# A change to a kernel

A Trainium2 kernel in raw Bass. Each change is traced through the code before it is run; then its result is given, and at the end why.

## The inputs

From the reference program:

~~~python
kernel_name = 'mk_adaln_ffn_d2_seqx_r2_d96e78'
~~~

The reference program's inputs, by name, type and shape:

~~~text
x: float32 [32, 128, 2048]
cond_128: float32 [32, 128]
fside_S_0: float32 [128]
L0_cond_weight: float32 [128, 32, 9]
L0_cond_c_weight: float32 [128, 128]
L0_ffn_gate: float32 [8, 16]
L0_ffn_kernel: float32 [2048, 2048]
L0_ffn_bias: float32 [2048]
L0_ffn_lora_A: float32 [16, 32, 2048]
L0_ffn_lora_B: float32 [16, 2048, 32]
L0_ffn_lora_A_shared: float32 [32, 2048]
L0_ffn_lora_B_shared: float32 [2048, 32]
L1_cond_W0: float32 [128, 128]
L1_cond_b0: float32 [128]
L1_cond_W1: float32 [128, 128]
L1_cond_b1: float32 [128]
L1_cond_W2: float32 [128, 8]
L1_cond_b2: float32 [8]
L1_cond_weight: float32 [8, 128, 128, 1]
L1_cond_bias_k: float32 [8, 128]
L1_ffn_Wq: float32 [64, 2048]
L1_ffn_Wr: float32 [48, 64]
L1_ffn_aux_keys: float32 [512, 64]
L1_ffn_aux_values: float32 [512, 2048]
L1_ffn_Wvd: float32 [128, 2048]
L1_ffn_Wvu: float32 [2048, 128]
L1_ffn_Wu1: float32 [512, 2048]
L1_ffn_bu1: float32 [512]
L1_ffn_Wu2: float32 [1, 512]
L1_ffn_bu2: float32 [1]
L1_ffn_gate_w1: float32 []
L1_ffn_gate_bias: float32 []
L1_ffn_log_rel: float32 [512]
~~~

## The kernel

This version passes the check below. Parts that the changes do not touch are left out, as marked.

~~~python
from contextlib import ExitStack
import concourse.bass as bass
from concourse import mybir
P = 128
N, C, L = 32, 128, 2048
TAPS, PAD, GROUPS = 9, 4, 4
GC = C // GROUPS
PH = P // GC
M = L // PH
MC = M // P
KC = L // P
B, SPB = 8, N // 8
NL, R = 16, 32
NJ = NL * R // P
HALF = L // 2
NE = 8
BOT, RD, NS, VB, UH = 64, 48, 512, 128, 512
TAU_LOW, TAU_HIGH, EARLY_EXIT = 0.5, 2.0, 0.05
STEPS = 8
GSTEPS, GHALF = 10, 6
FAR = -3.0e38
BANK = 512
F32 = mybir.dt.float32
F32R = mybir.dt.float32r
ALU = mybir.AluOpType
ACT = mybir.ActivationFunctionType
AX_X = mybir.AxisListType.X
class Places:
    def __init__(self, nc, ctx, stage):
        self.nc, self.ctx, self.stage = nc, ctx, stage
    def sb(self, name, shape, dt=F32):
        return self.ctx.enter_context(self.nc.sbuf_tensor(f"{self.stage}_{name}", shape, dt))
    def split(self, name, shape):
        offset = -(-self.nc.sbuf_base // 32) * 32
        low = self.sb(name, shape, F32R)
        return self.nc.alloc_sbuf_tensor_at(f"{self.stage}_{name}_raw", shape, F32, offset=offset), low
    def sem(self, name):
        return self.ctx.enter_context(self.nc.semaphore(f"{self.stage}_{name}"))
def load_taps(sp, a, taps, taps_in):
# ... lines 40 to 49 left out
def prologue(nc, ps, a, scr, taps, xb, crow_bc):
    PIECE = 4 * BANK
    with ExitStack() as ctx:
        at = Places(nc, ctx, "pro")
# ... lines 54 to 67 left out
        G = at.sb("G", [P, NJ, B * R])
# ... lines 69 to 96 left out
        x_in = [at.sem(f"x_in{i}") for i in range(2)]
# ... lines 98 to 166 left out
        def _(pool):
            pool.memset(ident[:, :], 0.0).then_inc(id0, 1)
            pool.wait_ge(id0, 1)
            pool.affine_select(out=ident[:, :], in_=ident[:, :], compare_op=ALU.not_equal, fill=1.0,
                               base=0, pattern=[[-1, P]], channel_multiplier=1).then_inc(id1, 1)
        @block.scalar
        def _(act):
            act.wait_ge(mlp_mm, 1)
            act.activation(h1[:, :], ps[0][:, 0:N], ACT.Gelu, bias=b0[:, 0:1]).then_inc(mlp_act, 1)
            act.wait_ge(mlp_mm, 2)
            act.activation(h2[:, :], ps[1][:, 0:N], ACT.Gelu, bias=b1[:, 0:1]).then_inc(mlp_act, 1)
            act.wait_ge(soft, 3)
            act.activation(ex[:, :], lg[:, :], ACT.Exp, bias=nmx[:, 0:1]).then_inc(soft_act, 1)
# ... lines 180 to 284 left out
def kernel_chunks(a, half):
    rows = a["kernel"].rearrange("(c m q) d -> c q m d", m=P, q=PH)
    return rows[:, :, :, half * HALF:(half + 1) * HALF]
def convolve(nc, ps, a, scr, khi, klo, taps, xb, crow_bc):
    BODY = 2 * SPB
    AHEAD = SPB
    with ExitStack() as ctx:
        at = Places(nc, ctx, "conv")
        ct = [at.sb(f"ct{i}", [P, KC, C]) for i in range(2)]
        la = [at.sb(f"la{i}", [P, KC, 2 * R]) for i in range(2)]
        axs = [at.sb(f"axs{i}", [2 * R, P]) for i in range(2)]
        kst = [at.sb(f"kst{i}", [P, HALF]) for i in range(2)]
        k_in = [at.sem(f"k_in{i}") for i in range(2)]
        k_hi, k_lo = at.sem("k_hi"), at.sem("k_lo")
        x_in = [at.sem(f"x_in{i}") for i in range(2)]
# ... lines 300 to 308 left out
        def _(sp):
            with sp.Fori(1, N // 2) as i:
                for u in range(2):
                    sp.wait_ge(conv_mm, MC * (2 * i + u - 1))
                    load_x(sp, a, xb, x_in, 2 * i + u, u)
            for i in range(2):
                sp.wait_ge(ct_st[i], 16 + 16 * N // 2)
                sp.wait_ge(ax_st[i], 16 + 16 * N // 2)
        @block.gpsimd
        def _(pool):
            kern = kernel_chunks(a, 0)
            with pool.Fori(0, B // 2) as i:
                for u in range(2):
                    pool.wait_ge(ax_mm, SPB * (2 * i + u - 1) + AHEAD)
                    pool.dma_start(la[u][:, :, :], scr["la"][2 * i + u]).then_inc(la_in[u], 16)
                    for v in range(2):
                        pool.wait_ge(k_lo, PH * i + 2 * u + v + 1)
                        pool.dma_start(kst[v][:, :], kern[i, 2 * u + v]).then_inc(k_in[v], 16)
        @block.tensor
        def _(pe):
            pe.sem_inc(ax_mm, AHEAD)
            for i in range(2):
                pe.sem_inc(x_in[i], 16)
            with pe.Fori(0, N // BODY) as i:
                for u in range(BODY):
                    n = BODY * i + u
                    pe.wait_ge(x_in[u % 2], 16 * (BODY // 2 * i + u // 2 + 1))
                    for mc in range(MC):
                        pe.wait_ge(conv_out, MC * n + mc + 1)
                        for g in range(GROUPS):
                            for s in range(3):
                                mm = pe.matmul(ps[mc][:, g * P:(g + 1) * P],
                                               xb[u % 2][:, g, P * mc + s:P * (mc + 1) + s],
                                               taps[:, s, g, :], start=(s == 0), stop=(s == 2))
                        mm.then_inc(conv_mm, 1)
                    if u % SPB == 0:
                        pe.wait_ge(la_in[u // SPB], 16 * (i + 1))
                    pe.wait_ge(ax_out, n + 1)
                    for kc in range(KC):
                        if kc % PH == 0:
                            pe.wait_ge(conv_out, MC + MC * n + kc // PH + 1)
                        mm = pe.matmul(ps[4 + u % 2][0:2 * R, 0:P], la[u // SPB][:, kc, :], ct[u % 2][:, kc, :],
                                       start=(kc == 0), stop=(kc == KC - 1))
                    mm.then_inc(ax_mm, 1)
        @block.vector
        def _(dve):
            dve.sem_inc(conv_out, MC)
            dve.sem_inc(k_lo, 2)
            with dve.Fori(0, N // BODY) as i:
                for u in range(BODY):
                    n = BODY * i + u
                    ctx_row = crow_bc[:, n, :].rearrange("p (g o) -> p g o", g=GROUPS)
                    ctx_row = ctx_row.unsqueeze(2).to_broadcast([P, GROUPS, PH, GC])
                    dve.wait_ge(ax_mm, n - 1 + AHEAD)
                    dve.wait_ge(ct_st[u % 2], 16 * (BODY // 2 * i + u // 2 + 1))
                    for mc in range(MC):
                        dve.wait_ge(conv_mm, MC * n + mc + 1)
                        dst = ct[u % 2][:, PH * mc:PH * (mc + 1), :].rearrange("p q (g o) -> p g q o", g=GROUPS)
                        src = ps[mc][:, :].rearrange("p (g q o) -> p g q o", g=GROUPS, q=PH)
                        dve.tensor_tensor(dst, src, ctx_row, ALU.add).then_inc(conv_out, 1)
                    if u % 2:
                        v = u // 2
                        kc = PH * i + v
                        dve.wait_ge(k_in[v % 2], 16 * (2 * i + v // 2 + 1))
                        dve.tensor_scalar(khi[:, kc, :], kst[v % 2][:, :], 1.0, None, ALU.mult).then_inc(k_hi, 1)
                        dve.wait_ge(k_hi, kc + 1)
                        dve.tensor_tensor(klo[:, kc, :], kst[v % 2][:, :], khi[:, kc, :].bitcast(F32),
                                          ALU.subtract).then_inc(k_lo, 1)
        @block.scalar
        def _(act):
            act.sem_inc(ax_out, 2)
            for i in range(2):
                act.sem_inc(ct_st[i], 16)
                act.sem_inc(ax_st[i], 16)
            with act.Fori(0, N // 2) as i:
                for u in range(2):
                    n = 2 * i + u
                    act.wait_ge(conv_out, MC + MC * (n + 1))
                    act.dma_start(scr["ct"][n], ct[u][:, :, :].rearrange("p k c -> p (k c)")).then_inc(ct_st[u], 16)
                    act.wait_ge(ax_mm, n + 1 + AHEAD)
                    act.wait_ge(ax_st[u], 16 * (i + 1))
                    act.activation(axs[u][:, :], ps[4 + u][0:2 * R, 0:P], ACT.Copy).then_inc(ax_out, 1)
                    act.wait_ge(ax_out, 2 + n + 1)
                    act.dma_start(scr["ax"][n], axs[u][:, :]).then_inc(ax_st[u], 16)
def project(nc, ps, a, scr, khi, klo, st_all):
    KR = 2 * R + 1
    QK = KC // 4
    with ExitStack() as ctx:
        at = Places(nc, ctx, "proj")
        kst = [at.sb(f"kst{i}", [P, HALF]) for i in range(2)]
        craw = [at.sb(f"craw{i}", [P, KC, C]) for i in range(2)]
        chi = at.sb("chi", [P, KC, C], F32R)
        clo = at.sb("clo", [P, KC, C], F32R)
        yo = [at.sb(f"yo{i}", [P, HALF]) for i in range(2)]
        zo = [at.sb(f"zo{i}", [P, HALF]) for i in range(2)]
        ag = [at.sb(f"ag{i}", [P, C]) for i in range(2)]
        zb = [at.sb(f"zb{i}", [P, 1]) for i in range(2)]
        st = at.sb("st", [P, 2, 6])
        axr = [at.sb(f"axr{i}", [KR, P]) for i in range(2)]
        axh = [at.sb(f"axh{i}", [KR, P], F32R) for i in range(2)]
        axl = [at.sb(f"axl{i}", [KR, P], F32R) for i in range(2)]
        braw = at.sb("braw", [KR, HALF])
        bhi = at.sb("bhi", [KR, HALF], F32R)
        blo = at.sb("blo", [KR, HALF], F32R)
        k_in = [at.sem(f"k_in{i}") for i in range(2)]
        k_hi, k_lo = at.sem("k_hi"), at.sem("k_lo")
        c_in = [at.sem(f"c_in{i}") for i in range(2)]
        x_in = [at.sem(f"x_in{i}") for i in range(2)]
        ag_in = [at.sem(f"ag_in{i}") for i in range(2)]
        ax_in = [at.sem(f"ax_in{i}") for i in range(2)]
        b_in = at.sem("b_in")
        one = at.sem("one")
        c_hi, c_lo = at.sem("c_hi"), at.sem("c_lo")
        ax_hi, ax_lo = at.sem("ax_hi"), at.sem("ax_lo")
        b_hi, b_lo = at.sem("b_hi"), at.sem("b_lo")
        c_used = at.sem("c_used")
        lora_mm = at.sem("lora_mm")
        y_out = at.sem("y_out")
# ... lines 427 to 430 left out
        z_st = [at.sem(f"z_st{i}") for i in range(2)]
        yz_st = [at.sem(f"yz_st{i}") for i in range(2)]
        block = ctx.enter_context(nc.Block())
        def turn_of(half, b, u):
            return N * half + SPB * b + u, N // 2 * half + SPB // 2 * b + u // 2
        def after(half, b, u):
            if u + 1 < SPB:
                return half, b, u + 1
            if isinstance(b, int) and b == B - 1:
                return half + 1, 0, 0
            return half, b + 1, 0
        def before(half, b, u):
            if u:
                return half, b, u - 1
            if isinstance(b, int) and b == 0:
                return half - 1, B - 1, SPB - 1
            return half, b - 1, SPB - 1
        def bodies(eng, body):
            for half in range(2):
                body(half, 0)
                with eng.Fori(1, B - 1) as b:
                    body(half, b)
                body(half, B - 1)
        @block.sync
        def _(sp):
            def load(half, b, u):
                t, t2 = turn_of(half, b, u)
                n = SPB * b + u
                first = half == 0 and isinstance(b, int) and b == 0 and u < 2
                if not first:
                    sp.wait_ge(y_out, 2 + t - 1)
                sp.dma_start(craw[u % 2][:, :, :].rearrange("p k c -> p (k c)"), scr["ct"][n]).then_inc(c_in[u % 2], 16)
                sp.dma_start(axr[u % 2][0:2 * R, :], scr["ax"][n]).then_inc(ax_in[u % 2], 16)
                if not first:
                    sp.wait_ge(yz_st[u % 2], 16 * (t2 + 1))
                sp.dma_start(yo[u % 2][:, :], a["x"][n, :, half * HALF:(half + 1) * HALF]).then_inc(x_in[u % 2], 16)
                sp.dma_start(ag[u % 2][:, :], scr["agg"][n].rearrange("(i o) -> i o", o=C)).then_inc(ag_in[u % 2], 16)
                sp.dma_start(zb[u % 2][:, :], scr["aggb"][n].unsqueeze(1)).then_inc(ag_in[u % 2], 16)
            def body(half, b):
                for u in range(SPB):
                    load(half, b, u)
            bodies(sp, body)
            for i in range(2):
                sp.wait_ge(yz_st[i], 16 + 16 * N)
                sp.wait_ge(z_st[i], 16 + 16 * N)
        @block.gpsimd
        def _(pool):
            def load_b(half, b):
                pool.wait_ge(b_lo, B * half + b + 1)
                cols = slice(half * HALF, (half + 1) * HALF)
                pool.dma_start(braw[0:R, :], scr["lb"][b][:, cols]).then_inc(b_in, 16)
                pool.dma_start(braw[R:2 * R, :], a["lbS"][:, cols]).then_inc(b_in, 16)
                pool.dma_start(braw[2 * R:KR, :], a["ffn_bias"][:, cols]).then_inc(b_in, 16)
            with pool.Fori(0, B) as b:
                load_b(0, b)
            load_b(1, 0)
            kern = kernel_chunks(a, 1)
            for kc in range(KC):
                if kc >= 2:
                    pool.wait_ge(k_lo, kc - 1)
                pool.dma_start(kst[kc % 2][:, :], kern[kc // PH, kc % PH]).then_inc(k_in[kc % 2], 16)
            with pool.Fori(1, B) as b:
                load_b(1, b)
        def kernel_high(act, j):
            for kc in range(QK * j, QK * (j + 1)):
                act.wait_ge(k_in[kc % 2], 16 * (kc // 2 + 1))
                act.wait_ge(c_used, 4 + 4 * (N - 1) + j + 1)
                act.activation(khi[:, kc, :], kst[kc % 2][:, :], ACT.Copy).then_inc(k_hi, 1)
        def kernel_low(dve, j):
            for kc in range(QK * j, QK * (j + 1)):
                dve.wait_ge(k_hi, kc + 1)
                dve.tensor_tensor(klo[:, kc, :], kst[kc % 2][:, :], khi[:, kc, :].bitcast(F32),
                                  ALU.subtract).then_inc(k_lo, 1)
        def high(act, half, b, u, j):
            t, t2 = turn_of(half, b, u)
            if j == 0:
                act.wait_ge(c_in[u % 2], 16 * (t2 + 1))
            act.wait_ge(c_used, 4 * t + j + 1)
            act.activation(chi[:, QK * j:QK * (j + 1), :], craw[u % 2][:, QK * j:QK * (j + 1), :],
                           ACT.Copy).then_inc(c_hi, 1)
            if j == 1:
                act.wait_ge(ax_in[u % 2], 16 * (t2 + 1))
                act.wait_ge(lora_mm, t + 1)
                act.activation(axh[u % 2][:, :], axr[u % 2][:, :], ACT.Copy).then_inc(ax_hi, 1)
                if u == 0:
                    act.wait_ge(b_in, 48 * (B * half + b + 1))
                    act.wait_ge(lora_mm, 2 + t)
                    act.activation(bhi[:, :], braw[:, :], ACT.Copy).then_inc(b_hi, 1)
        def low(dve, half, b, u, j):
            t, t2 = turn_of(half, b, u)
            s = slice(QK * j, QK * (j + 1))
            dve.wait_ge(c_hi, 4 * t + j + 1)
            dve.tensor_tensor(clo[:, s, :], craw[u % 2][:, s, :], chi[:, s, :].bitcast(F32),
                              ALU.subtract).then_inc(c_lo, 1)
            if j == 1:
                dve.wait_ge(ax_hi, t + 1)
                dve.tensor_tensor(axl[u % 2][:, :], axr[u % 2][:, :], axh[u % 2][:, :].bitcast(F32),
                                  ALU.subtract).then_inc(ax_lo, 1)
                if u == 0:
                    dve.wait_ge(b_hi, B * half + b + 1)
                    dve.tensor_tensor(blo[:, :], braw[:, :], bhi[:, :].bitcast(F32),
                                      ALU.subtract).then_inc(b_lo, 1)
        def y_sum(dve, half, b, u):
            t, t2 = turn_of(half, b, u)
            dve.wait_ge(c_used, 4 + 4 * (t + 1))
            dve.wait_ge(x_in[u % 2], 16 * (t2 + 1))
            for h in range(2):
                s = slice(h * BANK, (h + 1) * BANK)
                add = dve.tensor_tensor(yo[u % 2][:, s], ps[2 * (u % 2) + h][:, :], yo[u % 2][:, s], ALU.add)
            add.then_inc(y_out, 1)
# ... lines 541 to 552 left out
        def z_use(dve, half, b, u):
            t, t2 = turn_of(half, b, u)
            dve.wait_ge(z_out, 1 + t + 1)
            for h in range(2):
                dve.bn_stats(st[:, h, :], zo[u % 2][:, h * BANK:(h + 1) * BANK]).then_inc(stats, 1)
            dve.tensor_tensor(yo[u % 2][:, :], yo[u % 2][:, :], zo[u % 2][:, :], ALU.add).then_inc(yz_out, 1)
            dve.wait_ge(stats, 2 * (t + 1))
            dve.tensor_scalar(st_all[:, SPB * b + u, 12 * half:12 * (half + 1)],
                              st[:, :, :].rearrange("p h s -> p (h s)"), 1.0, None, ALU.mult).then_inc(kept, 1)
            dve.wait_ge(kept, t + 1)
# ... lines 563 to 573 left out
        def _(act):
            for i in range(2):
                act.sem_inc(z_st[i], 16)
                act.sem_inc(yz_st[i], 16)
            act.sem_inc(z_out, 1)
            act.wait_ge(one, 2)
            for j in range(4):
                high(act, 0, 0, 0, j)
            def body(half, b):
                for u in range(SPB):
                    first, last, seam = edges(half, b, u)
                    for j in range(4):
                        if seam:
                            kernel_high(act, j)
                        if not last:
                            high(act, *after(half, b, u), j)
                        if j == 0 and not first:
                            z_copy(act, *before(half, b, u))
                        if j == 1 and not first:
                            yz_store(act, *before(half, b, u))
            bodies(act, body)
            z_copy(act, 1, B - 1, SPB - 1)
            yz_store(act, 1, B - 1, SPB - 1)
        @block.vector
        def _(dve):
            for i in range(2):
                dve.memset(axr[i][2 * R:KR, :], 1.0).then_inc(one, 1)
            dve.sem_inc(y_out, 2)
            dve.sem_inc(b_lo, 1)
            dve.sem_inc(yz_out, 2)
            for j in range(4):
                low(dve, 0, 0, 0, j)
            def body(half, b):
                for u in range(SPB):
                    first, last, seam = edges(half, b, u)
                    for j in range(4):
                        if j == 2 and not first:
                            z_use(dve, *before(half, b, u))
                        if j == 3:
                            y_sum(dve, half, b, u)
                        if seam:
                            kernel_low(dve, j)
                        if not last:
                            low(dve, *after(half, b, u), j)
            bodies(dve, body)
            z_use(dve, 1, B - 1, SPB - 1)
        @block.tensor
        def _(pe):
            pe.sem_inc(c_used, 4)
            pe.sem_inc(lora_mm, 2)
            def z_of(half, b, u):
                t, t2 = turn_of(half, b, u)
                pe.wait_ge(ag_in[u % 2], 32 * (t2 + 1))
                pe.wait_ge(z_out, t + 1)
                pe.wait_ge(y_out, 2 + t + 1)
                for h in range(2):
                    mm = pe.matmul(ps[4 + h][:, :], ag[u % 2][:, :], yo[u % 2][:, h * BANK:(h + 1) * BANK],
                                   start=True, stop=True)
                mm.then_inc(z_mm, 1)
            def turn(half, b, u):
                t, t2 = turn_of(half, b, u)
                first, last, seam = edges(half, b, u)
                out = [ps[2 * (u % 2) + h] for h in range(2)]
                pe.wait_ge(y_out, t + 1)
                for j in range(4):
                    if half == 1 and isinstance(b, int) and b == 0 and u == 0:
                        pe.wait_ge(k_lo, QK * (j + 1))
                    pe.wait_ge(c_lo, 4 * t + j + 1)
                    for kc in range(QK * j, QK * (j + 1)):
                        for lhs, parts in ((chi, (khi, klo)), (clo, (khi,))):
                            for h in range(2):
                                for rhs in parts:
                                    mm = pe.matmul(out[h][:, :], lhs[:, kc, :],
                                                   rhs[:, kc, h * BANK:(h + 1) * BANK],
                                                   start=(kc == 0 and lhs is chi and rhs is khi),
                                                   stop=(kc == KC - 1 and lhs is clo))
                    mm.then_inc(c_used, 1)
                    if j == 0 and not first:
                        z_of(*before(half, b, u))
                    if j == 1:
                        pe.wait_ge(ax_lo, t + 1)
                        pe.wait_ge(b_lo, B * half + b + 2)
                        for lhs, parts in ((axh[u % 2], (bhi, blo)), (axl[u % 2], (bhi,))):
                            for h in range(2):
                                for rhs in parts:
                                    mm = pe.matmul(out[h][:, :], lhs[:, :], rhs[:, h * BANK:(h + 1) * BANK],
                                                   start=False, stop=False)
                        mm.then_inc(lora_mm, 1)
            def body(half, b):
                for u in range(SPB):
                    turn(half, b, u)
            bodies(pe, body)
            z_of(1, B - 1, SPB - 1)
def attend(nc, ps, a, scr, st_all, out):
    T4 = KC // 4
    HW = (UH + BOT) // 2
    t_ps, o_ps, u_ps, s_ps, a_ps = ps[0:2], ps[2:4], ps[4:6], ps[6], ps[7]
    Q, RQ = slice(0, P), slice(P, 2 * P)
    with ExitStack() as ctx:
        at = Places(nc, ctx, "att")
        ident = at.sb("ident", [P, P])
        wh = at.sb("wh", [P, KC, UH + BOT], F32R)
        wraw, wl = at.split("wl", [P, KC, UH + BOT])
        vh = at.sb("vh", [P, L], F32R)
        vraw, vl = at.split("vl", [P, L])
        vp = at.sb("vp", [P, NS // P, VB])
        keysT = at.sb("keysT", [BOT, NS])
        wrT = at.sb("wrT", [BOT, P])
# ... lines 682 to 686 left out
        half = at.sb("half", [P, 3])
# ... lines 688 to 691 left out
        mean = at.sb("mean", [P, 1])
        rmean = at.sb("rmean", [P, 1])
        nv = at.sb("nv", [P, N])
        z = [at.sb(f"z{i}", [P, L]) for i in range(2)]
        yz = [at.sb(f"yz{i}", [P, L]) for i in range(2)]
        zh = at.sb("zh", [P, KC, P], F32R)
        zl = at.sb("zl", [P, KC, P], F32R)
        q = at.sb("q", [P, P])
        qT = at.sb("qT", [BOT, P])
        rqT = at.sb("rqT", [RD, P])
# ... lines 702 to 716 left out
        rh = at.sb("rh", [P, P], F32R)
        rl = at.sb("rl", [P, P], F32R)
        id0, id1, small_in, wr0, q0 = (at.sem(s) for s in ("id0", "id1", "small_in", "wr0", "q0"))
        w_in = [at.sem(f"w_in{t}") for t in range(KC // 2)]
        w_hi, w_lo, v_in, v_hi, v_lo = (at.sem(s) for s in ("w_hi", "w_lo", "v_in", "v_hi", "v_lo"))
        var_ok, log_ok, tot_ok, mean_ok, half_ok = (at.sem(s) for s in ("var_ok", "log_ok", "tot_ok", "mean_ok", "half_ok"))
        z_in = [at.sem(f"z_in{i}") for i in range(2)]
        yz_in = [at.sem(f"yz_in{i}") for i in range(2)]
# ... lines 725 to 735 left out
        block = ctx.enter_context(nc.Block())
        @block.sync
        def _(sp):
            sp.dma_start(z[0][:, :], scr["z"][0]).then_inc(z_in[0], 16)
            for t in range(KC // 2):
                sp.dma_start(wraw[:, 2 * t:2 * t + 2, :], a["wuq"][2 * t * P:2 * (t + 1) * P, :]
                             .rearrange("(k p) n -> p k n", p=P)).then_inc(w_in[t], 16)
            sp.dma_start(z[1][:, :], scr["z"][1]).then_inc(z_in[1], 16)
            sp.dma_start(vraw[:, :], a["wvuT"]).then_inc(v_in, 16)
            with sp.Fori(1, N // 2) as i:
                for u in range(2):
                    n = 2 * i + u
                    sp.wait_ge(t_mm, 4 * (n - 1))
                    sp.dma_start(z[u][:, :], scr["z"][n]).then_inc(z_in[u], 16)
            for i in range(2):
                sp.wait_ge(o_st[i], 16 + 16 * N // 2)
        @block.gpsimd
        def _(pool):
            pool.memset(ident[:, :], 0.0).then_inc(id0, 1)
            pool.wait_ge(id0, 1)
            pool.affine_select(out=ident[:, :], in_=ident[:, :], compare_op=ALU.not_equal, fill=1.0,
                               base=0, pattern=[[-1, P]], channel_multiplier=1).then_inc(id1, 1)
            small = [(bu1[:, :], a["bu1"].to_broadcast([P, UH])),
                     (wu2[:, :], a["wu2"].to_broadcast([P, UH]))]
            small += [(cst[:, k:k + 1], a[name].to_broadcast([P, 1]))
                      for k, name in enumerate(("bu2", "gate_w1", "gate_bias"))]
            small += [(keysT[:, :], a["keysT"]), (rkT[:, :], scr["rkT"]),
                      (lrel[:, :], a["log_rel"].to_broadcast([P, NS])),
                      (vp[:, :, :].rearrange("p c v -> p (c v)"), scr["vp"])]
            for dst, src in small:
                pool.dma_start(dst, src).then_inc(small_in, 16)
            pool.wait_ge(wr0, 1)
            pool.dma_start(wrT[:, 0:RD], a["wrT"]).then_inc(small_in, 16)
            pool.wait_ge(log_ok, 1)
            pool.partition_all_reduce(total[:, :], lsum[:, :], P, bass.bass_isa.ReduceOp.add).then_inc(tot_ok, 1)
            for u in range(2):
                pool.dma_start(yz[u][:, :], scr["yz"][u]).then_inc(yz_in[u], 16)
            with pool.Fori(1, N // 2) as i:
                for u in range(2):
                    pool.wait_ge(o_st[u], 16 * (i + 1))
                    pool.dma_start(yz[u][:, :], scr["yz"][2 * i + u]).then_inc(yz_in[u], 16)
        @block.tensor
        def _(pe):
            pe.wait_ge(id1, 1)
            def turn(n, i, u, j, first=False):
                if j == 0:
                    pe.wait_ge(z_in[u], 16 * (i + 1))
                if not (first and j < 2):
                    pe.wait_ge(z_lo, 4 * n + j - 1)
                for k in range(4):
                    mm = pe.transpose(t_ps[j % 2][:, k * P:(k + 1) * P],
                                      z[u][:, (4 * j + k) * P:(4 * j + k + 1) * P], ident[:, :])
                mm.then_inc(t_mm, 1)
            def heads(n, j, first):
                if j == 0 and not first:
                    pe.wait_ge(u_add, n)
                pe.wait_ge(z_lo, 4 * n + j + 1)
                if first:
                    pe.wait_ge(w_lo, 2 * (j + 1))
                for k in range(T4 * j, T4 * (j + 1)):
                    for lhs, parts in ((zh, (wh, wl)), (zl, (wh,))):
                        for w in parts:
# ... lines 798 to 874 left out
        def _(act):
# ... lines 876 to 878 left out
            def high(n, j, first=False):
                act.wait_ge(t_mm, 4 * n + j + 1)
                if not first:
                    act.wait_ge(u_mm, 4 * (n - 1) + j + 1)
                act.activation(zh[:, T4 * j:T4 * (j + 1), :],
                               t_ps[j % 2][:, :].rearrange("p (k c) -> p k c", c=P), ACT.Copy).then_inc(z_hi, 1)
# ... lines 885 to 930 left out
                gate_2(n)
            high(0, 0, first=True)
            high(0, 1, first=True)
            for t in range(KC // 2):
                s = slice(2 * t, 2 * t + 2)
                act.wait_ge(w_in[t], 16)
                act.activation(wh[:, s, :], wraw[:, s, :], ACT.Copy).then_inc(w_hi, 1)
                if t in (4, 6):
                    high(0, t // 2, first=True)
            act.wait_ge(var_ok, N)
            act.activation(logv[:, :], mv[:, :, 1], ACT.Ln, bias=1.0, accum_out=lsum[:, :]).then_inc(log_ok, 1)
            act.wait_ge(v_in, 16)
# ... lines 943 to 951 left out
        def _(dve):
# ... lines 953 to 956 left out
            def low(n, j):
                dve.wait_ge(z_hi, 4 * n + j + 1)
                s = slice(T4 * j, T4 * (j + 1))
                dve.tensor_tensor(zl[:, s, :], t_ps[j % 2][:, :].rearrange("p (k c) -> p k c", c=P),
                                  zh[:, s, :].bitcast(F32), ALU.subtract).then_inc(z_lo, 1)
# ... lines 962 to 1045 left out
                gate_end(n)
            low(0, 0)
            low(0, 1)
            for t in range(KC // 2):
                dve.wait_ge(w_hi, t + 1)
                s = slice(2 * t, 2 * t + 2)
                dve.tensor_tensor(wl[:, s, :], wraw[:, s, :], wh[:, s, :].bitcast(F32), ALU.subtract).then_inc(w_lo, 1)
                if t in (4, 6):
                    low(0, t // 2)
            for n in range(N):
                dve.bn_aggr(mv[:, n, :], st_all[:, n, :]).then_inc(var_ok, 1)
            dve.wait_ge(small_in, 16 * 10)
# ... lines 1058 to 1073 left out
def program(nc, a, out):
    def dram(name, shape):
        return nc.dram_tensor(name, shape, F32, kind="Internal").ap()
    scr = {
        "crow": dram("scr_crow", (N, C)), "aggb": dram("scr_aggb", (N, C)),
        "agg": dram("scr_agg", (N, C * C)), "la": dram("scr_la", (B, P, KC, 2 * R)),
        "lb": dram("scr_lb", (B, R, L)), "ct": dram("scr_ct", (N, P, KC * C)),
        "vp": dram("scr_vp", (P, NS // P * VB)), "rkT": dram("scr_rkT", (RD, NS)),
        "ax": dram("scr_ax", (N, 2 * R, P)), "z": dram("scr_z", (N, C, L)), "yz": dram("scr_yz", (N, C, L)),
    }
    with ExitStack() as ctx:
        ps = [ctx.enter_context(nc.psum_tensor(f"bank{i}", [P, BANK], F32)) for i in range(8)]
        st_all = ctx.enter_context(nc.sbuf_tensor("st_all", [P, N, 24], F32))
        with ExitStack() as kctx:
            with ExitStack() as cctx:
                taps = cctx.enter_context(nc.sbuf_tensor("taps", [P, 3, GROUPS, PH * GC], F32))
                xb = [cctx.enter_context(nc.sbuf_tensor(f"xb{i}", [P, GROUPS, M + 2], F32)) for i in range(2)]
                crow_bc = cctx.enter_context(nc.sbuf_tensor("crow_bc", [P, N, C], F32))
                prologue(nc, ps, a, scr, taps, xb, crow_bc)
                khi = kctx.enter_context(nc.sbuf_tensor("khi", [P, KC, HALF], F32R, side="right"))
                klo = kctx.enter_context(nc.sbuf_tensor("klo", [P, KC, HALF], F32R, side="right"))
                convolve(nc, ps, a, scr, khi, klo, taps, xb, crow_bc)
            project(nc, ps, a, scr, khi, klo, st_all)
        attend(nc, ps, a, scr, st_all, out)
def kernel(**inputs):
    import numpy as np
    import concourse.bacc as bacc
    from concourse.bass_utils import run_bass_kernel_spmd
    x = np.asarray(inputs["x"])
# ... lines 1103 to 1136 left out
    for name, w in laid.items():
        w = np.ascontiguousarray(w)
        arrays[f"in_{name}"] = w
        a[name] = nc.dram_tensor(f"in_{name}", w.shape, mybir.dt.from_np(w.dtype), kind="ExternalInput").ap()
    out = nc.dram_tensor("out", (N, C, L), F32, kind="ExternalOutput").ap()
# ... lines 1142 to 1145 left out
~~~

## The check

Each version is built for the chip and then run in the instruction-level simulator with its race detector on. The run must end, and the outputs must be finite and agree with the reference within bounds. A version can fail by a data race, a semaphore race, a deadlock, NaN or inf, wrong values, a read of memory that it has not written, or a refusal by the build. The simulator fills memory that was never written with NaN and refuses most reads of bytes that still belong to an earlier tile. The race detector takes semaphore waits and drains, with what follows from them, as order. Queue order serves between TensorE's matmuls and transposes, except in the row-tile case below; on another engine it does not order a compute instruction's write after an earlier compute instruction's read, whatever the distance. It also counts as data races, when nothing orders them, two engines on one PSUM bank and 32-partition quadrant, reads included; two matmuls from different row tiles of one tiling mode into one bank and quadrant; and two Pool instructions in which different Q7 cores both read or both write the same 16 partitions, the cores being counted from each operand's start partition. A wait on an engine's compute instruction covers its earlier compute instructions. Most reads of SBUF or PSUM bytes last written under another tensor's name are refused, padding included.

## Change 1, to the kernel above

~~~diff
--- before.py
+++ after.py
@@ -1,4 +1,5 @@
 from contextlib import ExitStack
+import numpy as np
 import concourse.bass as bass
 from concourse import mybir
 P = 128
@@ -30,10 +31,6 @@
         self.nc, self.ctx, self.stage = nc, ctx, stage
     def sb(self, name, shape, dt=F32):
         return self.ctx.enter_context(self.nc.sbuf_tensor(f"{self.stage}_{name}", shape, dt))
-    def split(self, name, shape):
-        offset = -(-self.nc.sbuf_base // 32) * 32
-        low = self.sb(name, shape, F32R)
-        return self.nc.alloc_sbuf_tensor_at(f"{self.stage}_{name}_raw", shape, F32, offset=offset), low
     def sem(self, name):
         return self.ctx.enter_context(self.nc.semaphore(f"{self.stage}_{name}"))
 def load_taps(sp, a, taps, taps_in):
@@ -285,7 +282,7 @@
 def kernel_chunks(a, half):
     rows = a["kernel"].rearrange("(c m q) d -> c q m d", m=P, q=PH)
     return rows[:, :, :, half * HALF:(half + 1) * HALF]
-def convolve(nc, ps, a, scr, khi, klo, taps, xb, crow_bc):
+def convolve(nc, ps, a, scr, khi, klo, kraw, taps, xb, crow_bc):
     BODY = 2 * SPB
     AHEAD = SPB
     with ExitStack() as ctx:
@@ -293,7 +290,6 @@
         ct = [at.sb(f"ct{i}", [P, KC, C]) for i in range(2)]
         la = [at.sb(f"la{i}", [P, KC, 2 * R]) for i in range(2)]
         axs = [at.sb(f"axs{i}", [2 * R, P]) for i in range(2)]
-        kst = [at.sb(f"kst{i}", [P, HALF]) for i in range(2)]
         k_in = [at.sem(f"k_in{i}") for i in range(2)]
         k_hi, k_lo = at.sem("k_hi"), at.sem("k_lo")
         x_in = [at.sem(f"x_in{i}") for i in range(2)]
@@ -323,7 +319,7 @@
                     pool.dma_start(la[u][:, :, :], scr["la"][2 * i + u]).then_inc(la_in[u], 16)
                     for v in range(2):
                         pool.wait_ge(k_lo, PH * i + 2 * u + v + 1)
-                        pool.dma_start(kst[v][:, :], kern[i, 2 * u + v]).then_inc(k_in[v], 16)
+                        pool.dma_start(kraw[:, PH * i + 2 * u + v, :], kern[i, 2 * u + v]).then_inc(k_in[v], 16)
         @block.tensor
         def _(pe):
             pe.sem_inc(ax_mm, AHEAD)
@@ -370,9 +366,9 @@
                         v = u // 2
                         kc = PH * i + v
                         dve.wait_ge(k_in[v % 2], 16 * (2 * i + v // 2 + 1))
-                        dve.tensor_scalar(khi[:, kc, :], kst[v % 2][:, :], 1.0, None, ALU.mult).then_inc(k_hi, 1)
+                        dve.tensor_scalar(khi[:, kc, :], kraw[:, kc, :], 1.0, None, ALU.mult).then_inc(k_hi, 1)
                         dve.wait_ge(k_hi, kc + 1)
-                        dve.tensor_tensor(klo[:, kc, :], kst[v % 2][:, :], khi[:, kc, :].bitcast(F32),
+                        dve.tensor_tensor(klo[:, kc, :], kraw[:, kc, :], khi[:, kc, :].bitcast(F32),
                                           ALU.subtract).then_inc(k_lo, 1)
         @block.scalar
         def _(act):
@@ -390,13 +386,12 @@
                     act.activation(axs[u][:, :], ps[4 + u][0:2 * R, 0:P], ACT.Copy).then_inc(ax_out, 1)
                     act.wait_ge(ax_out, 2 + n + 1)
                     act.dma_start(scr["ax"][n], axs[u][:, :]).then_inc(ax_st[u], 16)
-def project(nc, ps, a, scr, khi, klo, st_all):
-    KR = 2 * R + 1
+def project(nc, ps, a, scr, khi, klo, kraw, st_all, raw, wh, wl, wraw):
+    AR = 2 * R
     QK = KC // 4
     with ExitStack() as ctx:
         at = Places(nc, ctx, "proj")
-        kst = [at.sb(f"kst{i}", [P, HALF]) for i in range(2)]
-        craw = [at.sb(f"craw{i}", [P, KC, C]) for i in range(2)]
+        craw = [raw[i][:, :].rearrange("p (k c) -> p k c", c=C) for i in range(2)]
         chi = at.sb("chi", [P, KC, C], F32R)
         clo = at.sb("clo", [P, KC, C], F32R)
         yo = [at.sb(f"yo{i}", [P, HALF]) for i in range(2)]
@@ -404,20 +399,22 @@
         ag = [at.sb(f"ag{i}", [P, C]) for i in range(2)]
         zb = [at.sb(f"zb{i}", [P, 1]) for i in range(2)]
         st = at.sb("st", [P, 2, 6])
-        axr = [at.sb(f"axr{i}", [KR, P]) for i in range(2)]
-        axh = [at.sb(f"axh{i}", [KR, P], F32R) for i in range(2)]
-        axl = [at.sb(f"axl{i}", [KR, P], F32R) for i in range(2)]
-        braw = at.sb("braw", [KR, HALF])
-        bhi = at.sb("bhi", [KR, HALF], F32R)
-        blo = at.sb("blo", [KR, HALF], F32R)
-        k_in = [at.sem(f"k_in{i}") for i in range(2)]
+        axr = [at.sb(f"axr{i}", [P, P]) for i in range(2)]
+        axp = [at.sb(f"axp{i}", [P, P], F32R) for i in range(2)]
+        braw = at.sb("braw", [P, HALF])
+        bhi = at.sb("bhi", [P, HALF], F32R)
+        blo = at.sb("blo", [P, HALF], F32R)
+        bias = at.sb("bias", [P, HALF])
+        k_in = [at.sem(f"k_in{t}") for t in range(KC // 2)]
         k_hi, k_lo = at.sem("k_hi"), at.sem("k_lo")
+        w_in = [at.sem(f"w_in{t}") for t in range(KC // 2)]
+        w_hi, w_lo, z0_in = at.sem("w_hi"), at.sem("w_lo"), at.sem("z0_in")
+        bias_in, biased = at.sem("bias_in"), at.sem("biased")
         c_in = [at.sem(f"c_in{i}") for i in range(2)]
         x_in = [at.sem(f"x_in{i}") for i in range(2)]
         ag_in = [at.sem(f"ag_in{i}") for i in range(2)]
         ax_in = [at.sem(f"ax_in{i}") for i in range(2)]
         b_in = at.sem("b_in")
-        one = at.sem("one")
         c_hi, c_lo = at.sem("c_hi"), at.sem("c_lo")
         ax_hi, ax_lo = at.sem("ax_hi"), at.sem("ax_lo")
         b_hi, b_lo = at.sem("b_hi"), at.sem("b_lo")
@@ -445,6 +442,8 @@
             if isinstance(b, int) and b == 0:
                 return half - 1, B - 1, SPB - 1
             return half, b - 1, SPB - 1
+        def weights_after(t):
+            return (2 * (t + 1) * (UH + BOT) - 1) // (QK * HALF)
         def bodies(eng, body):
             for half in range(2):
                 body(half, 0)
@@ -460,7 +459,8 @@
                 if not first:
                     sp.wait_ge(y_out, 2 + t - 1)
                 sp.dma_start(craw[u % 2][:, :, :].rearrange("p k c -> p (k c)"), scr["ct"][n]).then_inc(c_in[u % 2], 16)
-                sp.dma_start(axr[u % 2][0:2 * R, :], scr["ax"][n]).then_inc(ax_in[u % 2], 16)
+                for i in range(2):
+                    sp.dma_start(axr[u % 2][i * AR:(i + 1) * AR, :], scr["ax"][n]).then_inc(ax_in[u % 2], 16)
                 if not first:
                     sp.wait_ge(yz_st[u % 2], 16 * (t2 + 1))
                 sp.dma_start(yo[u % 2][:, :], a["x"][n, :, half * HALF:(half + 1) * HALF]).then_inc(x_in[u % 2], 16)
@@ -470,6 +470,10 @@
                 for u in range(SPB):
                     load(half, b, u)
             bodies(sp, body)
+            sp.wait_ge(y_out, 2 + 2 * N - 1)
+            sp.wait_ge(z_st[0], 16 + 16 * (N // 2 + 1))
+            sp.dma_start(raw[0][:, :], scr["z"][0]).then_inc(z0_in, 16)
+            sp.wait_ge(z0_in, 16)
             for i in range(2):
                 sp.wait_ge(yz_st[i], 16 + 16 * N)
                 sp.wait_ge(z_st[i], 16 + 16 * N)
@@ -478,28 +482,54 @@
             def load_b(half, b):
                 pool.wait_ge(b_lo, B * half + b + 1)
                 cols = slice(half * HALF, (half + 1) * HALF)
-                pool.dma_start(braw[0:R, :], scr["lb"][b][:, cols]).then_inc(b_in, 16)
-                pool.dma_start(braw[R:2 * R, :], a["lbS"][:, cols]).then_inc(b_in, 16)
-                pool.dma_start(braw[2 * R:KR, :], a["ffn_bias"][:, cols]).then_inc(b_in, 16)
+                for i in range(2):
+                    pool.dma_start(braw[i * AR:i * AR + R, :], scr["lb"][b][:, cols]).then_inc(b_in, 16)
+                    pool.dma_start(braw[i * AR + R:(i + 1) * AR, :], a["lbS"][:, cols]).then_inc(b_in, 16)
+            def load_bias(half):
+                pool.dma_start(bias[:, :], a["ffn_bias"][:, half * HALF:(half + 1) * HALF]
+                               .to_broadcast([P, HALF])).then_inc(bias_in, 16)
+            load_bias(0)
             with pool.Fori(0, B) as b:
                 load_b(0, b)
             load_b(1, 0)
             kern = kernel_chunks(a, 1)
-            for kc in range(KC):
-                if kc >= 2:
-                    pool.wait_ge(k_lo, kc - 1)
-                pool.dma_start(kst[kc % 2][:, :], kern[kc // PH, kc % PH]).then_inc(k_in[kc % 2], 16)
+            for t in range(KC // 2):
+                if t % 2 == 0:
+                    pool.wait_ge(c_used, 4 + 4 * (N - 1) + t // 2 + 1)
+                mc, q = divmod(2 * t, PH)
+                pool.dma_start(kraw[:, 2 * t:2 * t + 2, :],
+                               kern[mc, q:q + 2].rearrange("q m d -> m q d")).then_inc(k_in[t], 16)
+                if t == 0:
+                    pool.wait_ge(biased, N)
+                    load_bias(1)
             with pool.Fori(1, B) as b:
                 load_b(1, b)
+            for t in range(KC // 2):
+                pool.wait_ge(c_used, 4 + 4 * (2 * N - 1) + weights_after(t) + 1)
+                pool.dma_start(wraw[:, 2 * t:2 * t + 2, :], a["wuq"][2 * t * P:2 * (t + 1) * P, :]
+                               .rearrange("(k p) n -> p k n", p=P)).then_inc(w_in[t], 16)
+        def weights_high(act, j):
+            for t in range(KC // 2):
+                if weights_after(t) == j - 1:
+                    s = slice(2 * t, 2 * t + 2)
+                    act.wait_ge(w_in[t], 16)
+                    act.activation(wh[:, s, :], wraw[:, s, :], ACT.Copy).then_inc(w_hi, 1)
+        def weights_low(dve, j):
+            for t in range(KC // 2):
+                if weights_after(t) == j - 1:
+                    s = slice(2 * t, 2 * t + 2)
+                    dve.wait_ge(w_hi, t + 1)
+                    dve.tensor_tensor(wl[:, s, :], wraw[:, s, :], wh[:, s, :].bitcast(F32),
+                                      ALU.subtract).then_inc(w_lo, 1)
         def kernel_high(act, j):
             for kc in range(QK * j, QK * (j + 1)):
-                act.wait_ge(k_in[kc % 2], 16 * (kc // 2 + 1))
-                act.wait_ge(c_used, 4 + 4 * (N - 1) + j + 1)
-                act.activation(khi[:, kc, :], kst[kc % 2][:, :], ACT.Copy).then_inc(k_hi, 1)
+                if kc % 2 == 0:
+                    act.wait_ge(k_in[kc // 2], 16)
+                act.activation(khi[:, kc, :], kraw[:, kc, :], ACT.Copy).then_inc(k_hi, 1)
         def kernel_low(dve, j):
             for kc in range(QK * j, QK * (j + 1)):
                 dve.wait_ge(k_hi, kc + 1)
-                dve.tensor_tensor(klo[:, kc, :], kst[kc % 2][:, :], khi[:, kc, :].bitcast(F32),
+                dve.tensor_tensor(klo[:, kc, :], kraw[:, kc, :], khi[:, kc, :].bitcast(F32),
                                   ALU.subtract).then_inc(k_lo, 1)
         def high(act, half, b, u, j):
             t, t2 = turn_of(half, b, u)
@@ -509,11 +539,11 @@
             act.activation(chi[:, QK * j:QK * (j + 1), :], craw[u % 2][:, QK * j:QK * (j + 1), :],
                            ACT.Copy).then_inc(c_hi, 1)
             if j == 1:
-                act.wait_ge(ax_in[u % 2], 16 * (t2 + 1))
+                act.wait_ge(ax_in[u % 2], 32 * (t2 + 1))
                 act.wait_ge(lora_mm, t + 1)
-                act.activation(axh[u % 2][:, :], axr[u % 2][:, :], ACT.Copy).then_inc(ax_hi, 1)
+                act.activation(axp[u % 2][:, :], axr[u % 2][:, :], ACT.Copy).then_inc(ax_hi, 1)
                 if u == 0:
-                    act.wait_ge(b_in, 48 * (B * half + b + 1))
+                    act.wait_ge(b_in, 64 * (B * half + b + 1))
                     act.wait_ge(lora_mm, 2 + t)
                     act.activation(bhi[:, :], braw[:, :], ACT.Copy).then_inc(b_hi, 1)
         def low(dve, half, b, u, j):
@@ -524,16 +554,22 @@
                               ALU.subtract).then_inc(c_lo, 1)
             if j == 1:
                 dve.wait_ge(ax_hi, t + 1)
-                dve.tensor_tensor(axl[u % 2][:, :], axr[u % 2][:, :], axh[u % 2][:, :].bitcast(F32),
+                dve.tensor_tensor(axp[u % 2][AR:P, :], axr[u % 2][AR:P, :], axp[u % 2][AR:P, :].bitcast(F32),
                                   ALU.subtract).then_inc(ax_lo, 1)
                 if u == 0:
                     dve.wait_ge(b_hi, B * half + b + 1)
                     dve.tensor_tensor(blo[:, :], braw[:, :], bhi[:, :].bitcast(F32),
                                       ALU.subtract).then_inc(b_lo, 1)
+        def x_bias(dve, half, b, u):
+            t, t2 = turn_of(half, b, u)
+            if u == 0 and isinstance(b, int) and b == 0:
+                dve.wait_ge(bias_in, 16 * (half + 1))
+            dve.wait_ge(x_in[u % 2], 16 * (t2 + 1))
+            dve.tensor_tensor(yo[u % 2][:, :], yo[u % 2][:, :], bias[:, :], ALU.add).then_inc(biased, 1)
         def y_sum(dve, half, b, u):
             t, t2 = turn_of(half, b, u)
             dve.wait_ge(c_used, 4 + 4 * (t + 1))
-            dve.wait_ge(x_in[u % 2], 16 * (t2 + 1))
+            dve.wait_ge(biased, t + 1)
             for h in range(2):
                 s = slice(h * BANK, (h + 1) * BANK)
                 add = dve.tensor_tensor(yo[u % 2][:, s], ps[2 * (u % 2) + h][:, :], yo[u % 2][:, s], ALU.add)
@@ -576,7 +612,6 @@
                 act.sem_inc(z_st[i], 16)
                 act.sem_inc(yz_st[i], 16)
             act.sem_inc(z_out, 1)
-            act.wait_ge(one, 2)
             for j in range(4):
                 high(act, 0, 0, 0, j)
             def body(half, b):
@@ -587,6 +622,8 @@
                             kernel_high(act, j)
                         if not last:
                             high(act, *after(half, b, u), j)
+                        elif j:
+                            weights_high(act, j)
                         if j == 0 and not first:
                             z_copy(act, *before(half, b, u))
                         if j == 1 and not first:
@@ -596,8 +633,6 @@
             yz_store(act, 1, B - 1, SPB - 1)
         @block.vector
         def _(dve):
-            for i in range(2):
-                dve.memset(axr[i][2 * R:KR, :], 1.0).then_inc(one, 1)
             dve.sem_inc(y_out, 2)
             dve.sem_inc(b_lo, 1)
             dve.sem_inc(yz_out, 2)
@@ -607,6 +642,8 @@
                 for u in range(SPB):
                     first, last, seam = edges(half, b, u)
                     for j in range(4):
+                        if j == 1:
+                            x_bias(dve, half, b, u)
                         if j == 2 and not first:
                             z_use(dve, *before(half, b, u))
                         if j == 3:
@@ -615,6 +652,8 @@
                             kernel_low(dve, j)
                         if not last:
                             low(dve, *after(half, b, u), j)
+                        elif j:
+                            weights_low(dve, j)
             bodies(dve, body)
             z_use(dve, 1, B - 1, SPB - 1)
         @block.tensor
@@ -653,18 +692,17 @@
                     if j == 1:
                         pe.wait_ge(ax_lo, t + 1)
                         pe.wait_ge(b_lo, B * half + b + 2)
-                        for lhs, parts in ((axh[u % 2], (bhi, blo)), (axl[u % 2], (bhi,))):
-                            for h in range(2):
-                                for rhs in parts:
-                                    mm = pe.matmul(out[h][:, :], lhs[:, :], rhs[:, h * BANK:(h + 1) * BANK],
-                                                   start=False, stop=False)
+                        for h in range(2):
+                            for rhs in (bhi, blo):
+                                mm = pe.matmul(out[h][:, :], axp[u % 2][:, :], rhs[:, h * BANK:(h + 1) * BANK],
+                                               start=False, stop=False)
                         mm.then_inc(lora_mm, 1)
             def body(half, b):
                 for u in range(SPB):
                     turn(half, b, u)
             bodies(pe, body)
             z_of(1, B - 1, SPB - 1)
-def attend(nc, ps, a, scr, st_all, out):
+def attend(nc, ps, a, scr, st_all, z, wh, wl, zh, zl, vh, vl, vraw, out):
     T4 = KC // 4
     HW = (UH + BOT) // 2
     t_ps, o_ps, u_ps, s_ps, a_ps = ps[0:2], ps[2:4], ps[4:6], ps[6], ps[7]
@@ -672,10 +710,6 @@
     with ExitStack() as ctx:
         at = Places(nc, ctx, "att")
         ident = at.sb("ident", [P, P])
-        wh = at.sb("wh", [P, KC, UH + BOT], F32R)
-        wraw, wl = at.split("wl", [P, KC, UH + BOT])
-        vh = at.sb("vh", [P, L], F32R)
-        vraw, vl = at.split("vl", [P, L])
         vp = at.sb("vp", [P, NS // P, VB])
         keysT = at.sb("keysT", [BOT, NS])
         wrT = at.sb("wrT", [BOT, P])
@@ -692,10 +726,7 @@
         mean = at.sb("mean", [P, 1])
         rmean = at.sb("rmean", [P, 1])
         nv = at.sb("nv", [P, N])
-        z = [at.sb(f"z{i}", [P, L]) for i in range(2)]
         yz = [at.sb(f"yz{i}", [P, L]) for i in range(2)]
-        zh = at.sb("zh", [P, KC, P], F32R)
-        zl = at.sb("zl", [P, KC, P], F32R)
         q = at.sb("q", [P, P])
         qT = at.sb("qT", [BOT, P])
         rqT = at.sb("rqT", [RD, P])
@@ -717,8 +748,7 @@
         rh = at.sb("rh", [P, P], F32R)
         rl = at.sb("rl", [P, P], F32R)
         id0, id1, small_in, wr0, q0 = (at.sem(s) for s in ("id0", "id1", "small_in", "wr0", "q0"))
-        w_in = [at.sem(f"w_in{t}") for t in range(KC // 2)]
-        w_hi, w_lo, v_in, v_hi, v_lo = (at.sem(s) for s in ("w_hi", "w_lo", "v_in", "v_hi", "v_lo"))
+        v_in, v_hi, v_lo = at.sem("v_in"), at.sem("v_hi"), at.sem("v_lo")
         var_ok, log_ok, tot_ok, mean_ok, half_ok = (at.sem(s) for s in ("var_ok", "log_ok", "tot_ok", "mean_ok", "half_ok"))
         z_in = [at.sem(f"z_in{i}") for i in range(2)]
         yz_in = [at.sem(f"yz_in{i}") for i in range(2)]
@@ -736,10 +766,6 @@
         block = ctx.enter_context(nc.Block())
         @block.sync
         def _(sp):
-            sp.dma_start(z[0][:, :], scr["z"][0]).then_inc(z_in[0], 16)
-            for t in range(KC // 2):
-                sp.dma_start(wraw[:, 2 * t:2 * t + 2, :], a["wuq"][2 * t * P:2 * (t + 1) * P, :]
-                             .rearrange("(k p) n -> p k n", p=P)).then_inc(w_in[t], 16)
             sp.dma_start(z[1][:, :], scr["z"][1]).then_inc(z_in[1], 16)
             sp.dma_start(vraw[:, :], a["wvuT"]).then_inc(v_in, 16)
             with sp.Fori(1, N // 2) as i:
@@ -776,6 +802,7 @@
                     pool.dma_start(yz[u][:, :], scr["yz"][2 * i + u]).then_inc(yz_in[u], 16)
         @block.tensor
         def _(pe):
+            pe.sem_inc(z_in[0], 16)
             pe.wait_ge(id1, 1)
             def turn(n, i, u, j, first=False):
                 if j == 0:
@@ -790,8 +817,6 @@
                 if j == 0 and not first:
                     pe.wait_ge(u_add, n)
                 pe.wait_ge(z_lo, 4 * n + j + 1)
-                if first:
-                    pe.wait_ge(w_lo, 2 * (j + 1))
                 for k in range(T4 * j, T4 * (j + 1)):
                     for lhs, parts in ((zh, (wh, wl)), (zl, (wh,))):
                         for w in parts:
@@ -931,12 +956,8 @@
                 gate_2(n)
             high(0, 0, first=True)
             high(0, 1, first=True)
-            for t in range(KC // 2):
-                s = slice(2 * t, 2 * t + 2)
-                act.wait_ge(w_in[t], 16)
-                act.activation(wh[:, s, :], wraw[:, s, :], ACT.Copy).then_inc(w_hi, 1)
-                if t in (4, 6):
-                    high(0, t // 2, first=True)
+            high(0, 2, first=True)
+            high(0, 3, first=True)
             act.wait_ge(var_ok, N)
             act.activation(logv[:, :], mv[:, :, 1], ACT.Ln, bias=1.0, accum_out=lsum[:, :]).then_inc(log_ok, 1)
             act.wait_ge(v_in, 16)
@@ -1046,12 +1067,8 @@
                 gate_end(n)
             low(0, 0)
             low(0, 1)
-            for t in range(KC // 2):
-                dve.wait_ge(w_hi, t + 1)
-                s = slice(2 * t, 2 * t + 2)
-                dve.tensor_tensor(wl[:, s, :], wraw[:, s, :], wh[:, s, :].bitcast(F32), ALU.subtract).then_inc(w_lo, 1)
-                if t in (4, 6):
-                    low(0, t // 2)
+            low(0, 2)
+            low(0, 3)
             for n in range(N):
                 dve.bn_aggr(mv[:, n, :], st_all[:, n, :]).then_inc(var_ok, 1)
             dve.wait_ge(small_in, 16 * 10)
@@ -1091,12 +1108,25 @@
                 crow_bc = cctx.enter_context(nc.sbuf_tensor("crow_bc", [P, N, C], F32))
                 prologue(nc, ps, a, scr, taps, xb, crow_bc)
                 khi = kctx.enter_context(nc.sbuf_tensor("khi", [P, KC, HALF], F32R, side="right"))
+                hi_at = nc.sbuf_top
                 klo = kctx.enter_context(nc.sbuf_tensor("klo", [P, KC, HALF], F32R, side="right"))
-                convolve(nc, ps, a, scr, khi, klo, taps, xb, crow_bc)
-            project(nc, ps, a, scr, khi, klo, st_all)
-        attend(nc, ps, a, scr, st_all, out)
+                lo_at = nc.sbuf_top
+                def over(name, shape, dt, at):
+                    return nc.alloc_sbuf_tensor_at(name, shape, dt, offset=at), at + 4 * int(np.prod(shape[1:]))
+                kraw, _ = over("kraw", [P, KC, HALF], F32, lo_at)
+                wh, end = over("wh", [P, KC, UH + BOT], F32R, hi_at)
+                zh, end = over("zh", [P, KC, P], F32R, end)
+                vh, end = over("vh", [P, L], F32R, end)
+                wraw, _ = over("wraw", [P, KC, UH + BOT], F32, lo_at)
+                wl, end = over("wl", [P, KC, UH + BOT], F32R, lo_at)
+                zl, end = over("zl", [P, KC, P], F32R, end)
+                vraw, _ = over("vraw", [P, L], F32, end)
+                vl, end = over("vl", [P, L], F32R, end)
+                convolve(nc, ps, a, scr, khi, klo, kraw, taps, xb, crow_bc)
+            raw = [kctx.enter_context(nc.sbuf_tensor(f"raw{i}", [P, L], F32)) for i in range(2)]
+            project(nc, ps, a, scr, khi, klo, kraw, st_all, raw, wh, wl, wraw)
+            attend(nc, ps, a, scr, st_all, raw, wh, wl, zh, zl, vh, vl, vraw, out)
 def kernel(**inputs):
-    import numpy as np
     import concourse.bacc as bacc
     from concourse.bass_utils import run_bass_kernel_spmd
     x = np.asarray(inputs["x"])
~~~

### Trace

1. Hunks in order.
 - `import numpy as np` moves to the top. `Places.split` goes.
 - `convolve`: `kst` goes, and `kraw[:, kc, :]` is the landing place of the kernel chunks.
 - `project`, buffers: `craw` is a view of `raw`. `axr` and `braw` grow to 128 partitions. `axp` replaces `axh`/`axl`. `bias` is new, as are the semaphores `k_in[0..7]`, `w_in`, `w_hi`, `w_lo`, `z0_in`, `bias_in`, `biased`. `one` goes.
 - `project`, SP: two `axr` loads per turn, and a last load of z[0] into `raw[0]`.
 - `project`, Pool: four `braw` loads, `load_bias`, paired kernel loads into `kraw`, and `wuq` loads into `wraw`.
 - `project`, ACT/DVE: `weights_high/low`, `kernel_high` without its `c_used` wait, and `x_bias`.
 - `project`, PE: the low-rank part becomes one K=128 product pair.
 - `attend`: the weight split goes, and z, wh, wl, zh, zl, vh, vl, vraw arrive as arguments.
 - `program`: overlays over khi and klo, `raw` allocated in `kctx`, `attend` inside `kctx`.

2. Overlays. khi and klo are 16·1024·4 = 65536 bytes per partition each. `wh` 16·576·4 = 36864, `zh` 8192 and `vh` 8192 make 53248, which fits in khi. `wl`, `zl`, `vl` make the same in klo. `kraw` and `wraw` start at `lo_at`, on the bytes of klo and wl.
 The in-place subtract reads `kraw[:, kc, :]` and writes `klo[:, kc, :]`, same bytes and element order. The removed `split` gave wl and its raw tensor that same relation. Each name is written before it is read: `kraw` by the Pool DMA, klo by DVE, then read by PE as klo.

3. Space. `project` held kst 8 KiB, craw 16, ax 3 and b 12; it now holds raw 16, ax 2, b and bias 16. It shrinks. `attend` gives up 120 KiB of its own tensors and keeps 128 + 16 KiB, a growth of 24 KiB. Its full total includes omitted lines and cannot be formed; the printed remainder (yz 16 KiB, some 2 KiB tables) is far below the roughly 61 KiB left.

4. `convolve` loads. `pool.wait_ge(k_lo, PH * i + 2 * u + v + 1)` still gates each load two chunks behind. Every kc has its own `kraw` slot, so no slot is rewritten. `k_in[v]` counts 16 per load, and the DVE wait is `16 * (2 * i + v // 2 + 1)`. For i=0, DVE's v=2 needs k_in[0] = 32, the second load on that semaphore (u=1, v=0). It closes on the unchanged counts.

5. Low-rank product. `axp` is 128×128: ACT copies both halves of `axr`, then DVE replaces partitions 64..127 by raw minus rounded. `braw` repeats the 64 rows. The products with `bhi` and `blo` give (hi+lo)·bhi + (hi+lo)·blo. The bias row has gone and `x_bias` adds it to `yo` instead. Counts: two axr loads make 32 per turn and the wait is `32 * (t2 + 1)`; four b loads make 64 and the wait is `64 * (...)`. All DVE operands of that subtract start at partition 64. ACT overwrites axp only after `lora_mm, t + 1`, and PE reads it only after `ax_lo, t + 1`. No fault here.

6. Bias on `yo`. `x_bias` waits for `x_in` of the turn, and `y_sum` waits `biased, t + 1`. `load_bias(1)` overwrites `bias` after `biased` reaches N = 32, when all 32 reads of half 0 have ended. The data order is sound. What Pool holds back while it waits is the subject of step 8.

7. Kernel loads of half 1, data order. For even t, Pool waits `c_used >= 4 + 4*31 + t//2 + 1`: turn 31 has finished quarter t//2. Chunks 2t and 2t+1 lie in that quarter, since QK = 4. PE's reads of klo and khi there are over, and ACT's write of khi follows through `k_in[kc // 2]`. So dropping the `c_used` wait from `kernel_high` opens no race.

8. Kernel loads of half 1, progress. Pool's order is: DMA for t=0 (chunks 0, 1), then
 `if t == 0: pool.wait_ge(biased, N)` and `load_bias(1)`, then t=1 (chunks 2, 3).
 Question: can `biased` reach 32 before chunks 2 and 3 have come?
 - `biased` gets one increment per turn, in `x_bias`, called at `if j == 1`. The 32nd belongs to turn 31, that is (half 0, b = 7, u = 3).
 - If turn 31 is the seam, DVE at j = 0 of that turn runs `kernel_low(dve, 0)` before it comes to j = 1. That is kc = 0..3, with waits `k_hi >= 1, 2, 3, 4`.
 - ACT raises `k_hi` in `kernel_high(act, 0)`. At kc = 2 it waits `k_in[1] >= 16`.
 - `k_in[1]` is raised only by the t = 1 load, which stands behind Pool's wait for `biased >= 32`.
 With values: `biased` = 31 after turn 30, k_in[0] = 16, k_hi = 2, k_lo = 2. Pool waits for DVE, DVE for ACT, ACT for Pool. These are in-order instruction streams, so none gets past its wait.

9. Is turn 31 the seam? The body of `edges` is left out, so the printed uses must settle it.
 - The old `kernel_high(act, j)` waited `c_used >= 4 + 4*(N-1) + j + 1`, turn 31's quarter j. The call beside it in a turn-31 seam, `high(act, *after(0, 7, 3), j)`, waits `c_used >= 4*32 + j + 1`, the same number. Were the seam turn 32, ACT would already have waited for 132 in `high` of turn 32 at j = 3, and the old wait would do nothing.
 - `turn` on PE unpacks `seam`, yet names turn 32 by hand: `half == 1 and isinstance(b, int) and b == 0 and u == 0`. That is needless if seam means turn 32.
 - PE needs `k_lo >= 4` at the start of turn 32, so producing the chunks during turn 31 fits the look-ahead.
 Turn 31 is strongly indicated. With a seam at turn 32 the 32nd `x_bias` would already have run and the cycle would not form; that is the remaining doubt.

10. Old version at this point. Pool's kernel loads waited only on `k_lo`, two chunks behind: chunk 2 after k_lo = 1, chunk 3 after k_lo = 2. Nothing there depended on a later j of DVE's turn 31. The cycle is new and holds on every schedule.

11. Weights at the end of `project`. `weights_after` for t = 0..7 gives 0,0,0,1,1,1,1,2. `weights_high(j)` takes t = 0–2 at j=1, 3–6 at j=2, 7 at j=3, so all eight are covered. Pool waits for turn 63's quarter, so klo and khi under `wraw` and `wh` have been read. At j = 1 the needed `c_used` is for quarter 0, which PE completes without DVE's x_bias of that turn. No second cycle appears.

12. `raw[0]` reload. SP waits `y_out >= 65`, so turn 62's sum is done; DVE's reads of craw[0] for that turn came earlier, and ACT's were awaited through `c_hi`. `z_st[0] >= 16 + 16*17` covers turns 0 and 32, both halves of z[0]. In `attend`, PE's `sem_inc(z_in[0], 16)` replaces the removed DMA's increment, and later loads wait for `t_mm`. The removed `w_lo` wait is covered by the end of `project`: DVE's `weights_low` precedes its last `z_use`, whose result leads to the `yz_st` that SP awaits.

13. Weighing. The overlays, counts and moved weight loads hold. The deciding place is Pool's wait for `biased` between kernel loads 0 and 1, against DVE's `kernel_low` at j = 0 of turn 31. The forecast is a hang in the middle of `project`, before any output is written, resting on the seam being turn 31 as the printed uses indicate.

Verdict before the run: it deadlocks (chance of passing: 10 in 100).

### Result

The version deadlocked.

~~~text
DeadlockException: Deadlock detected!
simulate(): machine quiescent with 19 timeline(s) still parked — deadlock:
  core 0 I-2181: parked on SemWait { wait: SyncWait { sync_type: semaphore, id: 204, ant_name: Some("proj_yz_st0"), wait_mode: sem_ge_imm, wait_value: Some(272), wait_reg: None }, receive_overhead_ns: 0 }
  core 0 I-2422: parked on SemWait { wait: SyncWait { sync_type: semaphore, id: 178, ant_name: Some("proj_biased"), wait_mode: sem_ge_imm, wait_value: Some(32), wait_reg: None }, receive_overhead_ns: 8 }
  core 0 I-2850: parked on SemWait { wait: SyncWait { sync_type: semaphore, id: 157, ant_name: Some("proj_k_in1"), wait_mode: sem_ge_imm, wait_value: Some(16), wait_reg: None }, receive_overhead_ns: 8 }
  core 0 I-3700: parked on SemWait { wait: SyncWait { sync_type: semaphore, id: 164, ant_name: Some("proj_k_hi"), wait_mode: sem_ge_imm, wait_value: Some(3), wait_reg: None }, receive_overhead_ns: 7 }
[cut]
~~~

## Trying a fix

Step 8 names this cycle: `proj_biased` at 32 is Pool's wait, `proj_k_in1` at 16 ACT's, `proj_k_hi` at 3 DVE's. The other parked waits are downstream or cut off. A repair must issue all kernel loads before Pool waits for `biased`, and keep that wait before `load_bias(1)`.

~~~diff
--- before.py
+++ after.py
@@ -500,7 +500,6 @@
                 pool.dma_start(kraw[:, 2 * t:2 * t + 2, :],
                                kern[mc, q:q + 2].rearrange("q m d -> m q d")).then_inc(k_in[t], 16)
-                if t == 0:
-                    pool.wait_ge(biased, N)
-                    load_bias(1)
+            pool.wait_ge(biased, N)
+            load_bias(1)
             with pool.Fori(1, B) as b:
                 load_b(1, b)
~~~

The kernel loads then wait only for `c_used` of turn 31, which PE reaches without that turn's `x_bias`. DVE passes `kernel_low` at j = 0, raises `biased` to 32, and turn 32 finds its bias because `bias_in` reaches 32. No count or space changes. The remaining risk is a second fault behind the hang, in the overlays, the moved weights or the preloaded z in `attend`; the recount found none. Chance of passing: 85 in 100.

The patched version passed the check.

The run confirms the cure: the kernel loads no longer stand behind `pool.wait_ge(biased, N)`, and the outputs agree with the reference; the patched version was not run on a chip. The wait still guards `load_bias(1)`. What is given up is issuing that load between the kernel loads: it now follows the last of them, and so the wait for the last quarter of turn 31. The try said that a repair must issue all kernel loads before the wait, which is stricter than the cycle asks: only loads 0 and 1, which bring chunks 0 to 3, must come first, since DVE's `x_bias` of turn 31 comes after `kernel_low(dve, 0)` and before `kernel_low(dve, 1)`. No other printed place needs mending.

## Why change 1 failed

The deciding rule comes from the code: each stream meets its waits in program order, and a wait holds back every load written behind it. Before the change the bias came as a row of `braw` through `load_b`, so no wait for the use of a bias stood among the kernel loads.

A chip would hang as well (not run): the cycle lies in semaphore waits, and the Trainium skill names an unsatisfiable set of waits as a cause of kernel hangs.

The trace in hindsight. The forecast of the trace was right, and step 8 decided it. Step 9 rested on the left-out `edges`, inferring from the old `c_used` wait that the seam is turn 31; the first run's parked waits settle that doubt. Recounting gives 4 + 4*31 + j + 1 = 4*32 + j + 1, weight quarters 0,0,0,1,1,1,1,2, and 120 KiB given up against 144 KiB kept. Step 3 could not form the space total of `attend`; the passing run of the patched version, which leaves the allocations alone, settles that it fits. No second fault showed.

To carry over. When a wait is put between the loads of one queue, check that whatever raises the awaited semaphore does not first need, itself or through a wait on another stream, a load queued behind that wait.
